# A change to a kernel

A Trainium2 kernel in raw Bass for eight cores. Each change is traced through the code before it is run; then its result is given, and at the end why.

## The inputs

From the reference program:

~~~python
kernel_name = 'mk_macaron_d1_jaxref_1024_bb3f45'
def setup_inputs(seed: int = 0):
    np.random.seed(seed)
    _w = jnp.asarray
    def _L0_attn_setup():
        import jax, jax.numpy as jnp
        import numpy as np
        B, S, E, H = (4, 4096, 1024, 16)
        D = E // H
        def _xavier(key, out_f, in_f):
            lim = float(np.sqrt(6.0 / (in_f + out_f)))
            return jax.random.uniform(key, (out_f, in_f), jnp.float32, -lim, lim)
        def _feature_map(t):
            return jax.nn.elu(t) + 1.0
        key = jax.random.key(seed)
        ks = jax.random.split(key, 9)
        x = jax.random.normal(ks[0], (B, S, E), jnp.float32)
        Wq = _xavier(ks[1], E, E)
        Wk = _xavier(ks[2], E, E)
        Wv = _xavier(ks[3], E, E)
        Wo = _xavier(ks[4], E, E)
        bq = jnp.zeros((E,), jnp.float32)
        bk = jnp.zeros((E,), jnp.float32)
        bv = jnp.zeros((E,), jnp.float32)
        bo = jnp.zeros((E,), jnp.float32)
        return {'x': x, 'Wq': Wq, 'bq': bq, 'Wk': Wk, 'bk': bk, 'Wv': Wv, 'bv': bv, 'Wo': Wo, 'bo': bo}
    _L0_attn_in = _L0_attn_setup()
    def _L0_ffn_setup():
        import jax, jax.numpy as jnp
        import numpy as np
        DIM = 1024
        MOE_HID = 512
        SHARED_HID = 2048
        N_EXPERTS = 16
        TOP_K = 2
        NORM_TOPK_PROB = True
        key = jax.random.key(seed)
        ks = jax.random.split(key, 9)
        s = 0.02
        x = jax.random.normal(ks[0], (2, 1024, DIM), dtype=jnp.float32)
        Wg = jax.random.normal(ks[1], (N_EXPERTS, DIM), dtype=jnp.float32) * s
        We_gate = jax.random.normal(ks[2], (N_EXPERTS, MOE_HID, DIM), dtype=jnp.float32) * s
        We_up = jax.random.normal(ks[3], (N_EXPERTS, MOE_HID, DIM), dtype=jnp.float32) * s
        We_down = jax.random.normal(ks[4], (N_EXPERTS, DIM, MOE_HID), dtype=jnp.float32) * s
        Ws_gate = jax.random.normal(ks[5], (SHARED_HID, DIM), dtype=jnp.float32) * s
        Ws_up = jax.random.normal(ks[6], (SHARED_HID, DIM), dtype=jnp.float32) * s
        Ws_down = jax.random.normal(ks[7], (DIM, SHARED_HID), dtype=jnp.float32) * s
        Wsg = jax.random.normal(ks[8], (1, DIM), dtype=jnp.float32) * s
        return {'x': x, 'Wg': Wg, 'We_gate': We_gate, 'We_up': We_up, 'We_down': We_down, 'Ws_gate': Ws_gate, 'Ws_up': Ws_up, 'Ws_down': Ws_down, 'Wsg': Wsg}
    _L0_ffn_in = _L0_ffn_setup()
    _d = {
        "L0_attn_x": _L0_attn_in["x"],
        "L0_attn_Wq": _L0_attn_in["Wq"],
        "L0_attn_bq": _L0_attn_in["bq"],
        "L0_attn_Wk": _L0_attn_in["Wk"],
        "L0_attn_bk": _L0_attn_in["bk"],
        "L0_attn_Wv": _L0_attn_in["Wv"],
        "L0_attn_bv": _L0_attn_in["bv"],
        "L0_attn_Wo": _L0_attn_in["Wo"],
        "L0_attn_bo": _L0_attn_in["bo"],
        "L0_ffn_Wg": _L0_ffn_in["Wg"],
        "L0_ffn_We_gate": _L0_ffn_in["We_gate"],
        "L0_ffn_We_up": _L0_ffn_in["We_up"],
        "L0_ffn_We_down": _L0_ffn_in["We_down"],
        "L0_ffn_Ws_gate": _L0_ffn_in["Ws_gate"],
        "L0_ffn_Ws_up": _L0_ffn_in["Ws_up"],
        "L0_ffn_Ws_down": _L0_ffn_in["Ws_down"],
        "L0_ffn_Wsg": _L0_ffn_in["Wsg"],
    }
    _x0 = _d["L0_attn_x"]
    _d["L0_attn_x"] = jax.random.normal(jax.random.fold_in(jax.random.key(seed), 1), (8, 2048, 1024), dtype=_x0.dtype)
    del _x0
    return _d
~~~

## The kernel

This version passes the check below. Parts that the changes do not touch are left out, as marked.

~~~python
import numpy as np
from contextlib import ExitStack
import concourse.bass as bass
import concourse.mybir as mybir
from concourse.bass_utils import run_bass_kernel_spmd
F32 = mybir.dt.float32
BF16 = mybir.dt.bfloat16
I32 = mybir.dt.int32
AF = mybir.ActivationFunctionType
ALU = mybir.AluOpType
AX = mybir.AxisListType
D = 1024
T = 2048
KC = D // 128
NCH = T // 128
HID = 512
NEXP = 16
# ... lines 18 to 20 left out
LANES = 3
STEPS = 16
NSLOT = LANES * STEPS
NROW = NSLOT * 128
# ... lines 25 to 37 stand in the diff
    Wq_d = nc.dram_tensor("Wq_d", [128, KC * D], F32, kind="ExternalInput")
    Wk_d = nc.dram_tensor("Wk_d", [128, KC * D], F32, kind="ExternalInput")
    Wv_d = nc.dram_tensor("Wv_d", [128, KC * D], F32, kind="ExternalInput")
    Wo_d = nc.dram_tensor("Wo_d", [128, KC * D], F32, kind="ExternalInput")
    bq_d = nc.dram_tensor("bq_d", [128, KC], F32, kind="ExternalInput")
    bk_d = nc.dram_tensor("bk_d", [1, D], F32, kind="ExternalInput")
    bv_d = nc.dram_tensor("bv_d", [1, D], F32, kind="ExternalInput")
    bo_d = nc.dram_tensor("bo_d", [1, D], F32, kind="ExternalInput")
    wg_d = nc.dram_tensor("wg_d", [128, KC * 17], F32, kind="ExternalInput")
    WgA = nc.dram_tensor("WgA", [NEXP * 128, 4096], F32, kind="ExternalInput")
    WuA = nc.dram_tensor("WuA", [NEXP * 128, 4096], F32, kind="ExternalInput")
    WdA = nc.dram_tensor("WdA", [NEXP * 128, 4096], F32, kind="ExternalInput")
# ... lines 50 to 56 stand in the diff
    R1 = 16512
    R2 = R1 + 65536
    W3 = R2 + 32768
    SS = W3 + 73728
    WK = SS + 16384
    def at(name, off, shape, dtype=F32):
        return nc.alloc_sbuf_tensor_at(name, shape, dtype, offset=off)
    hsh = at("hsh", R1, [128, 16, T], BF16)
    xnTa = at("xnTa", R1, [128, KC, T], BF16)
    xn_tok = at("xn_tok", R1 + 32768, [128, NCH, D], BF16)
# ... lines 67 to 69 left out
    wgt = [at(f"wgt{l}", W3 + 24576 * l, [128, 4096], BF16) for l in range(LANES)]
    wup = [at(f"wup{l}", W3 + 24576 * l + 8192, [128, 4096], BF16) for l in range(LANES)]
    wdn = [at(f"wdn{l}", W3 + 24576 * l + 16384, [128, 4096], BF16) for l in range(LANES)]
# ... lines 73 to 81 left out
    Qf = [at(f"Qf{i}", W3 + 8192 * i, [128, KC, 512], BF16) for i in range(2)]
    x1r = [at(f"x1r{i}", W3 + 32768 + 4096 * i, [128, D]) for i in range(3)]
    Mw = at("Mw", W3 + 49152, [128, KC, D], BF16)
    KVTbd = at("KVTbd", W3 + 65536, [128, KC, 128], BF16)
    esel = at("esel", W3 + 67584, [16, KC * 128], BF16)
# ... lines 87 to 99 stand in the diff
    oh1 = at("oh1", WK + 3136, [128, 256])
    oh2 = at("oh2", WK + 4160, [128, 256])
    rM = at("rM", WK + 5184, [128, 272], BF16)
    rk = at("rk", WK + 5728, [128, 272])
    rT = at("rT", WK + 6816, [128, 256])
    cmp = at("cmp", WK + 7840, [128, 768])
    m1 = at("m1", WK + 10912, [128, 16])
    m2 = at("m2", WK + 10976, [128, 16])
    mx = at("mx", WK + 11040, [128, 16])
    nb = at("nb", WK + 11104, [128, 16])
    be = at("be", WK + 11168, [128, 16])
    bs = at("bs", WK + 11232, [128, 16])
# ... lines 112 to 117 stand in the diff
    kt = [at(f"kt{i}", WK + 4096 + 2048 * i, [128, 512]) for i in range(2)]
    kr = [at(f"kr{i}", WK + 8192 + 1024 * i, [128, 512], BF16) for i in range(2)]
    ke = [at(f"ke{i}", WK + 10240 + 1024 * i, [128, 512], BF16) for i in range(2)]
    Ksb = [at(f"Ksb{i}", WK + 12288 + 2048 * i, [128, D], BF16) for i in range(2)]
    Vsb = [at(f"Vsb{i}", WK + 16384 + 2048 * i, [128, D], BF16) for i in range(2)]
# ... lines 123 to 125 left out
    CO = WK + 21504
    identb = at("identb", CO, [128, 128], BF16)
# ... lines 128 to 130 left out
    posi = at("posi", CO + 1056, [128, 32], I32)
# ... lines 132 to 134 left out
    iotaB = at("iotaB", CO + 1504, [128, 48])
    iotaP = at("iotaP", CO + 1696, [128, 1])
# ... lines 137 to 141 left out
    sc = at("sc", CO + 2144, [128, 32])
    s2c = at("s2c", CO + 2272, [128, 16])
    mv = at("mv", CO + 2336, [128, NCH, 2])
    ve = at("ve", CO + 2464, [128, NCH])
    rs = at("rs", CO + 2528, [128, NCH])
# ... lines 147 to 152 stand in the diff
        htb = pb[3][:, :].bitcast(BF16)
        def sem(name):
# ... lines 155 to 171 stand in the diff
        s_sg, s_su, s_ssl, s_hs, s_sd = sem("s_sg"), sem("s_su"), sem("s_ssl"), sem("s_hs"), sem("s_sd")
        s_ex, s_scr, s_xa, s_xb, s_x1 = sem("s_ex"), sem("s_scr"), sem("s_xa"), sem("s_xb"), sem("s_x1")
        s_k, s_kt, s_kr, s_kn, s_ke, s_kf = sem("s_k"), sem("s_kt"), sem("s_kr"), sem("s_kn"), sem("s_ke"), sem("s_kf")
        s_v, s_vv, s_kv, s_ka, s_khl = sem("s_v"), sem("s_vv"), sem("s_kv"), sem("s_ka"), sem("s_khl")
        s_ks, s_ksm, s_kvt, s_m, s_ma, s_md = sem("s_ks"), sem("s_ksm"), sem("s_kvt"), sem("s_m"), sem("s_ma"), sem("s_md")
        s_q, s_qr, s_qn, s_qe, s_qf = sem("s_q"), sem("s_qr"), sem("s_qn"), sem("s_qe"), sem("s_qf")
        s_den, s_da, s_rbf, s_r, s_qz = sem("s_den"), sem("s_da"), sem("s_rbf"), sem("s_r"), sem("s_qz")
        s_o, s_xo, s_x2 = sem("s_o"), sem("s_xo"), sem("s_x2")
        block = ctx.enter_context(nc.Block())
        def wait(e, s, v):
            if v > 0:
                e.wait_ge(s, v)
        def half(ap, n):
            return ap[:, n * 512:(n + 1) * 512]
        def ch(c):
            return slice(c * 128, (c + 1) * 128)
        def over_e(tile, ncol, n):
            return bass.AP(tile, 0, [[tile.shape[1], 128], [1, ncol], [0, n]])
        def over_c(tile, n, ncol):
            return bass.AP(tile, 0, [[tile.shape[1], 128], [0, n], [1, ncol]])
# ... lines 192 to 197 stand in the diff
                i = n * 16 + c
                src = xn1[c % 2] if n == 1 else xn_tok[:, c, :]
                e.wait_ge(s_nx, i + 1)
                wait(e, s_xe, i)
                if n == 0 and c == 0:
                    e.wait_ge(s_c, 9)
                if n == 1 and c == 0:
                    e.wait_ge(s_bxe, NSLOT)
# ... lines 206 to 208 left out
            def lg(f, c):
                e.wait_ge(s_xe, LNF[f] * 16 + c + 1)
                if c == 0 and f == 0:
                    e.wait_ge(d_wg, 16)
# ... lines 213 to 218 left out
            def rank(f):
                e.wait_ge(s_rt, f * NRT + 16)
                if f == 1:
                    e.wait_ge(s_x2, 32)
                e.matmul(pb[4][:, 0:272], trib[:, :], rM[:, :], start=True, stop=False)
                for c in range(NCH):
                    m = e.matmul(bass.AP(pb[4], (c + 1) * 16, [[512, 128], [16, 16 - c], [1, 16]]), onesb[:, :],
# ... lines 226 to 231 stand in the diff
                e.wait_ge(d_ss[j % 4], 16 * (f * 4 + j // 4 + 1))
                wait(e, s_ssl, u)
                if u == 64:
                    e.wait_ge(s_da, 4)
                    e.wait_ge(s_qz, 32)
                for kc in range(KC):
                    m = e.matmul(pb[6][:, :], ss[j % 4][:, ch(kc)], xnT[:, kc, t * 512:(t + 1) * 512],
                                 start=(kc == 0), stop=(kc == KC - 1))
                m.then_inc(s_sg, 1)
                wait(e, s_hs, u)
                for kc in range(KC):
                    m = e.matmul(pb[7][:, :], ss[j % 4][:, ch(8 + kc)], xnT[:, kc, t * 512:(t + 1) * 512],
                                 start=(kc == 0), stop=(kc == KC - 1))
# ... lines 245 to 288 stand in the diff
            def hid_t(f, p):
                g = f * NSLOT + p
                e.wait_ge(s_h, g + 1)
                wait(e, s_hte, g)
                if p == 0:
                    e.wait_ge(s_rt, f * NRT + 1)
                for hc in range(4):
# ... lines 296 to 302 stand in the diff
                    gate_up(f, p)
                    if p + 1 < NSLOT:
                        bxt(f, p + 1)
# ... lines 306 to 315 left out
            def sh_down(f, c):
# ... lines 317 to 320 left out
                elif c == 1:
                    e.wait_ge(s_y0, NSLOT * (f + 1))
# ... lines 323 to 519 left out
        def _(e):
            def evac(n, c):
# ... lines 522 to 528 left out
                e.activation(dst[:, :, ch(c)], xtb.rearrange("p (k q) -> p k q", q=128), AF.Copy).then_inc(s_xe, 1)
            def s_silu(f, s):
                u = f * 64 + s
                e.wait_ge(s_sg, u + 1)
                wait(e, s_hs, u)
                e.activation(ssg[:, :], pb[6][:, :], AF.Silu).then_inc(s_ssl, 1)
            def blocks(f):
                for s in range(S_ROUTE[f] + 2, S_PRE[f]):
                    s_silu(f, s)
                e.wait_ge(s_rt, NRT * (f + 1))
                for p in range(-1, NSLOT + 1):
                    g = f * NSLOT + p
                    if 0 <= p < NSLOT:
                        e.wait_ge(s_g, g + 1)
                        wait(e, s_h, g)
# ... lines 544 to 551 stand in the diff
                        wait(e, d_ys[(p - 1) % 2], 16 * (f * 24 + (p - 1) // 2))
                        e.activation(half(ysb[(p - 1) % 2], 0), pb[4][:, :], AF.Copy).then_inc(s_y0, 1)
                    if 0 <= p < NSLOT:
                        for s in range(s_first(f, p), s_first(f, p + 1)):
                            s_silu(f, s)
                wait(e, s_scr, 8 * f)
                e.activation(ex[:, 0:16], dl[:, :], AF.Exp).then_inc(s_ex, 1)
                e.activation(ex[:, 16:32], l16[:, :], AF.Exp, scale=-1.0).then_inc(s_ex, 1)
            def key_map(c):
                for n in range(2):
                    i = 2 * c + n
                    e.wait_ge(s_kt, i + 1)
                    wait(e, s_kf, i - 1)
# ... lines 565 to 569 left out
            def query_map(t, qc):
                q = t * 8 + qc
                if q == 0:
                    e.wait_ge(s_kf, 32)
                    e.wait_ge(s_ke, 32)
                    e.wait_ge(s_nbq, 1)
                e.wait_ge(s_q, q + 1)
                wait(e, s_qf, q - 1)
                e.activation(kr[q % 2][:, :], pb[q % 2][:, :], AF.Relu, bias=bq[:, qc:qc + 1]).then_inc(s_qr, 1)
                wait(e, s_qe, q - 1)
                e.activation(kt[q % 2][:, :], pb[q % 2][:, :], AF.Relu, bias=nbq[:, qc:qc + 1],
                             scale=-1.0).then_inc(s_qn, 1)
                e.wait_ge(s_qn, q + 1)
                e.activation(ke[q % 2][:, :], kt[q % 2][:, :], AF.Exp, scale=-1.0).then_inc(s_qe, 1)
# ... lines 584 to 594 stand in the diff
            for c in range(NCH):
                evac(1, c)
                key_map(c)
# ... lines 598 to 625 left out
        def _(e):
# ... lines 627 to 636 left out
            def norm(n, c, src):
                i = n * 16 + c
                e.wait_ge(s_rs, i + 1)
                if n == 1:
                    if c == 0:
                        e.wait_ge(d_ys[0], 16 * 24)
                        e.wait_ge(d_ys[1], 16 * 24)
# ... lines 644 to 650 left out
                e.tensor_scalar(dst, src[:, :], mv[:, c, 0:1], rs[:, c:c + 1],
                                op0=ALU.subtract, op1=ALU.mult).then_inc(s_nx, 1)
            def s_mul(f, s):
                u = f * 64 + s
                j, t = SUNIT[s]
# ... lines 656 to 662 stand in the diff
            def route(f):
                b = f * NRT
                e.wait_ge(s_lg, f * 16 + 16)
                if f == 1:
# ... lines 667 to 672 left out
                    e.wait_ge(s_ex, 2)
                    e.wait_ge(s_scr, 8)
                    e.wait_ge(d_yg[0], 16 * 11)
# ... lines 676 to 686 stand in the diff
                e.tensor_copy(l16[:, :], bass.AP(rL, 16, [[272, 128], [17, 16]])).then_inc(s_rt, 1)
                e.tensor_reduce(m1[:, :], L3, axis=AX.X, op=ALU.max).then_inc(s_rt, 1)
                e.wait_ge(s_rt, b + 3)
                e.tensor_tensor(v3(rA, 16, 16), L3, over_e(m1, 16, 16), op=ALU.is_equal).then_inc(s_rt, 1)
                e.wait_ge(s_rt, b + 4)
                e.tensor_tensor(v3(rB, 16, 16), v3(rA, 16, 16), over_c(iotaD, 16, 16),
                                op=ALU.mult).then_inc(s_rt, 1)
                e.wait_ge(s_rt, b + 5)
                e.tensor_reduce(mx[:, :], v3(rB, 16, 16), axis=AX.X, op=ALU.max).then_inc(s_rt, 1)
                e.wait_ge(s_rt, b + 6)
                e.tensor_tensor(v3(oh1, 16, 16), v3(rB, 16, 16), over_e(mx, 16, 16),
                                op=ALU.is_equal).then_inc(s_rt, 1)
                e.wait_ge(s_rt, b + 7)
                e.scalar_tensor_tensor(v3(rA, 16, 16), v3(oh1, 16, 16), -BIG, L3,
                                       op0=ALU.mult, op1=ALU.add).then_inc(s_rt, 1)
                s_mul(f, S_ROUTE[f])
                e.wait_ge(s_rt, b + 8)
                e.tensor_reduce(m2[:, :], v3(rA, 16, 16), axis=AX.X, op=ALU.max).then_inc(s_rt, 1)
# ... lines 705 to 723 left out
                e.tensor_tensor(v3(cmp, 16, 16), bass.AP(rk, 256, [[272, 128], [1, 16], [0, 16]]),
                                over_c(iotaJ, 16, 16), op=ALU.is_gt).then_inc(s_rt, 1)
                e.wait_ge(s_rt, b + 18)
                e.tensor_reduce(nb[:, :], v3(cmp, 16, 16), axis=AX.X, op=ALU.add).then_inc(s_rt, 1)
# ... lines 728 to 731 left out
                e.tensor_tensor(bs[:, :], be[:, :], nb[:, :], op=ALU.subtract).then_inc(s_rt, 1)
                e.wait_ge(s_rt, b + 21)
                e.scalar_tensor_tensor(v3(rT, 16, 16), over_c(bs, 16, 16), 128.0,
                                       bass.AP(rk, 0, [[272, 128], [16, 16], [1, 16]]),
                                       op0=ALU.mult, op1=ALU.add).then_inc(s_rt, 1)
                e.wait_ge(s_rt, b + 22)
                e.tensor_tensor(rA[:, :], oh1[:, :], rT[:, :], op=ALU.mult).then_inc(s_rt, 1)
                e.tensor_tensor(rB[:, :], oh2[:, :], rT[:, :], op=ALU.mult).then_inc(s_rt, 1)
                e.wait_ge(s_rt, b + 23)
                e.tensor_reduce(posf[:, 0:16], v3(rA, 16, 16), axis=AX.X, op=ALU.add).then_inc(s_rt, 1)
                e.wait_ge(s_rt, b + 24)
# ... lines 743 to 767 stand in the diff
                    g = f * NSLOT + p
                    if p < NSLOT:
                        e.wait_ge(s_sl, g + 1)
                        e.wait_ge(s_u, g + 1)
                        wait(e, s_ht, g)
                        e.tensor_mul(ht[:, :], sg[:, :], pb[1][:, :]).then_inc(s_h, 1)
                    if p >= 1:
                        e.wait_ge(s_d, 2 * (g - 1) + 2)
                        wait(e, d_ys[(p - 1) % 2], 16 * (f * 24 + (p - 1) // 2))
# ... lines 777 to 784 stand in the diff
                b = 8 * f
                e.wait_ge(s_ex, 2 * f + 2)
                if f:
                    e.wait_ge(s_x1, 32)
                e.tensor_scalar(ex1[:, :], ex[:, :], 1.0, None, op0=ALU.add).then_inc(s_scr, 1)
# ... lines 790 to 792 left out
                e.tensor_scalar(sc[:, :], ex1[:, :], 0.5, None, op0=ALU.mult).then_inc(s_scr, 1)
                e.wait_ge(s_scr, b + 3)
                e.tensor_tensor(s2c[:, :], sc[:, 0:16], ex[:, 0:16], op=ALU.mult).then_inc(s_scr, 5)
                e.wait_ge(s_scr, b + 8)
            def combine_routed(f, c):
                y = f * 32 + 2 * c
                e.wait_ge(d_xr[f][c % 3], 16 * (c // 3 + 1))
                e.wait_ge(d_yg[y % 3], 16 * (y // 3 + 1))
                e.scalar_tensor_tensor(xin[c % 3][:, :], yg[y % 3][:, :], sc[:, c:c + 1], xin[c % 3][:, :],
                                       op0=ALU.mult, op1=ALU.add).then_inc(s_xa, 1)
# ... lines 803 to 959 left out
        def _(e):
# ... lines 961 to 969 left out
            def load_ss(f, j):
                if f == 0 and j >= 4:
                    s = 12 + j - 4 if j < 8 else 4 * (j - 4) + 3
                    e.wait_ge(s_su, s + 1)
                if f == 1 and j < 4:
                    e.wait_ge(s_k, 32)
                if f == 1 and j >= 4:
                    s = 12 + j - 4 if j < 8 else 4 * (j - 4) + 3
                    e.wait_ge(s_su, 64 + s + 1)
                e.dma_start(ss[j % 4][:, :], Ss_d[j, :, :]).then_inc(d_ss[j % 4], 16)
            def fetch(dst, table, b, s):
                e.indirect_dma_start(out=dst[:, :], out_offset=None, in_=table[:, :],
                                     in_offset=bass.IndirectOffsetOnAxis(ap=idx[:, b:b + 1], axis=0),
                                     bounds_check=last_row, oob_is_err=False).then_inc(s, 16)
            def load_gate(f, p):
                l = p % LANES
                if p >= LANES:
                    e.wait_ge(s_g, f * NSLOT + p - LANES + 1)
                fetch(wgt[l], WgA, blk(p), d_gt[l])
            def load_up(f, p):
                l = p % LANES
                if p >= LANES:
                    e.wait_ge(s_u, f * NSLOT + p - LANES + 1)
                fetch(wup[l], WuA, blk(p), d_up[l])
            def load_down(f, p):
                l = p % LANES
# ... lines 996 to 1059 stand in the diff
                        e.dma_start(wsd[:, :], Wsd_d[:, :]).then_inc(d_wsd, 16)
                        if f == 0:
                            e.dma_start(wk.rearrange("p k o -> p (k o)"), Wk_d[:, :]).then_inc(d_wk, 16)
            def gather(f, q):
                y = f * 32 + q
                c, k = q // 2, q % 2
                if q == 0:
                    e.wait_ge(s_d, 2 * NSLOT * (f + 1))
                    e.wait_ge(d_ys[0], 16 * 24 * (f + 1))
                    e.wait_ge(d_ys[1], 16 * 24 * (f + 1))
# ... lines 1070 to 1074 left out
                e.indirect_dma_start(out=yg[y % 3][:, :], out_offset=None, in_=y_d[:, :],
                                     in_offset=bass.IndirectOffsetOnAxis(ap=posi[:, i:i + 1], axis=0)
                                     ).then_inc(d_yg[y % 3], 16)
            e.memset(identb[:, :], 0.0).then_inc(s_c, 1)
            e.memset(onesb[:, :], 1.0).then_inc(s_c, 1)
            e.memset(mhalf[:, :], -0.5).then_inc(s_c, 1)
            e.dma_start(wg.rearrange("p k g -> p (k g)"), wg_d[:, :]).then_inc(d_wg, 16)
            e.wait_ge(s_c, 2)
            e.affine_select(out=identb[:, :], in_=identb[:, :], compare_op=ALU.not_equal, fill=1.0, base=0,
# ... lines 1084 to 1103 stand in the diff
            for q in range(3):
                gather(0, q)
            e.dma_start(wq.rearrange("p k o -> p (k o)"), Wq_d[:, :]).then_inc(d_wq, 16)
            def kacc(c):
# ... lines 1108 to 1110 left out
                else:
                    e.wait_ge(s_ka, c)
                    e.tensor_tensor(Kacc[:, :], Kacc[:, :], Ksb[c % 2][:, :], op=ALU.add).then_inc(s_ka, 1)
# ... lines 1114 to 1130 left out
            e.affine_select(out=bass.AP(esel, 0, [[KC * 128, 16], [128, KC], [64, 2], [1, 64]]),
                            in_=bass.AP(esel, 0, [[KC * 128, 16], [128, KC], [64, 2], [1, 64]]),
                            compare_op=ALU.not_equal, fill=1.0, base=0,
                            pattern=[[-2, KC], [-1, 2], [0, 64]], channel_multiplier=1).then_inc(s_es, 1)
# ... lines 1135 to 1139 left out
            e.tensor_tensor(kslo[:, :], Kacc[:, :], kshi[:, :], op=ALU.subtract).then_inc(s_khl, 1)
            e.wait_ge(s_kv, 16)
            e.memset(ksmat[:, :, :], 0.0).then_inc(s_z0, 1)
            for j in range(4):
                load_ss(1, j)
            def resid_bias(c):
                e.wait_ge(d_x1r[c % 3], 16 * (c // 3 + 1))
                e.tensor_tensor(x1r[c % 3][:, :], x1r[c % 3][:, :], bob[:, :], op=ALU.add).then_inc(s_xo, 1)
            for c in range(3):
                resid_bias(c)
            for c in range(NCH):
# ... lines 1151 to 1186 stand in the diff
                e.dma_start(xin[c][:, :], x_in[c * 128:(c + 1) * 128, :]).then_inc(d_xr[0][c], 16)
            e.dma_start(bkb[:, :], bass.AP(bk_d, 0, [[0, 128], [1, D]])).then_inc(d_bo, 16)
            e.dma_start(bvb[:, :], bass.AP(bv_d, 0, [[0, 128], [1, D]])).then_inc(d_bo, 16)
            e.dma_start(bob[:, :], bass.AP(bo_d, 0, [[0, 128], [1, D]])).then_inc(d_bo, 16)
            for c in range(NCH):
                e.wait_ge(s_x1, 2 * c + 2)
                e.dma_start(x1_d[c * 128:(c + 1) * 128, :], xin[c % 3][:, :]).then_inc(d_xst[c % 3], 16)
                if c + 3 < NCH:
                    e.wait_ge(d_xst[c % 3], 16 * (c // 3 + 1))
                    e.wait_ge(s_nx, 16 + c + 1)
# ... lines 1197 to 1201 left out
            e.wait_ge(s_khl, 2)
            for c in range(3):
                e.dma_start(x1r[c][:, :], x1_d[c * 128:(c + 1) * 128, :]).then_inc(d_x1r[c], 16)
# ... lines 1205 to 1213 stand in the diff
            for i in range(3):
                e.wait_ge(d_x2s[i], 16 * ((18 - i) // 3))
            for c in range(3):
# ... lines 1217 to 1226 left out
def _stage(inputs):
# ... lines 1228 to 1240 left out
    shared = {
# ... lines 1242 to 1270 left out
~~~

## The check

Each version is built for the chip and then run in the instruction-level simulator with its race detector on. The run must end, and the outputs must be finite and agree with the reference within bounds. A version can fail by a data race, a semaphore race, a deadlock, NaN or inf, wrong values, a read of memory that it has not written, or a refusal by the build. The simulator fills memory that was never written with NaN and refuses most reads of bytes that still belong to an earlier tile.

## Change 1, to the kernel above

~~~diff
--- before.py
+++ after.py
@@ -25,13 +25,14 @@
 SKIP = 65536.0
 SUNIT = [(s % 4, s // 4) if s < 16 else (s // 4, s % 4) for s in range(64)]
 S_ROUTE = (12, 3)
-S_PRE = (26, 20)
-S_SLOT = ([3, 2] + [1] * 33 + [0] * 13, [3, 2] + [1] * 39 + [0] * 7)
-NRT = 35
+S_PRE = (20, 13)
+S_SLOT = ([2] * 6 + [1] * 32 + [0] * 10, [2] * 13 + [1] * 25 + [0] * 10)
+NRT = 46
 def s_first(f, p):
     return S_PRE[f] + sum(S_SLOT[f][:p])
 def blk(p):
-    return (p % LANES) * STEPS + p // LANES
+    step = p // LANES
+    return (step, NSLOT - 1 - step, STEPS + step)[p % LANES]
 def build():
     nc = bass.Bass("TRN2", target_bir_lowering=False)
     x_in = nc.dram_tensor("x_in", [T, D], F32, kind="ExternalInput")
@@ -50,7 +51,7 @@
     Ss_d = nc.dram_tensor("Ss_d", [16, 128, 2048], F32, kind="ExternalInput")
     Wsd_d = nc.dram_tensor("Wsd_d", [128, 16 * D], F32, kind="ExternalInput")
     out = nc.dram_tensor("out", [T, D], F32, kind="ExternalOutput")
-    xs_d = nc.dram_tensor("xs_d", [NROW, D], BF16)
+    xn_d = nc.dram_tensor("xn_d", [T, D], BF16)
     y_d = nc.dram_tensor("y_d", [NROW, D], F32)
     x1_d = nc.dram_tensor("x1_d", [T, D], F32)
     x2_d = nc.dram_tensor("x2_d", [T, D], F32)
@@ -87,13 +88,13 @@
     ss = [at(f"ss{i}", SS + 4096 * i, [128, 2048], BF16) for i in range(4)]
     wk = at("wk", SS, [128, KC, D], BF16)
     ysb = [at(f"ysb{i}", WK + 4096 * i, [128, D]) for i in range(2)]
-    hT = [at(f"hT{i}", WK + 8192 + 1024 * i, [128, 512], BF16) for i in range(2)]
-    ht = at("ht", WK + 10240, [128, 512], BF16)
-    sg = at("sg", WK + 11264, [128, 512], BF16)
-    xgT = [at(f"xgT{i}", WK + 12288 + 2048 * i, [128, KC, 128], BF16) for i in range(2)]
-    xg = [at(f"xg{i}", WK + 16384 + 2048 * i, [128, D], BF16) for i in range(2)]
-    ssg = at("ssg", WK + 20480, [128, 512], BF16)
-    zt = at("zt", WK + 16384, [128, D], BF16)
+    hT = at("hT", WK + 8192, [128, 512], BF16)
+    ht = at("ht", WK + 9216, [128, 512], BF16)
+    sg = at("sg", WK + 10240, [128, 512], BF16)
+    xgT = at("xgT", WK + 11264, [128, KC, 128], BF16)
+    xg = [at(f"xg{i}", WK + 13312 + 2048 * i, [128, D], BF16) for i in range(3)]
+    ssg = at("ssg", WK + 19456, [128, 512], BF16)
+    iotaC = at("iotaC", WK + 20992, [128, 32])
     rL = at("rL", WK, [128, 17 * 16])
     rA = at("rA", WK + 1088, [128, 256])
     rB = at("rB", WK + 2112, [128, 256])
@@ -112,6 +113,13 @@
     eb = at("eb", WK + 11296, [128, 48])
     same = at("same", WK + 11488, [128, 48])
     posf = at("posf", WK + 11680, [128, 32])
+    rowf = at("rowf", WK + 11808, [128, 32])
+    blkf = at("blkf", WK + 11936, [128, 32])
+    blki = at("blki", WK + 12064, [128, 32], I32)
+    rowA = at("rowA", W3 + 49152, [128, 32, 128], BF16)
+    blkB = at("blkB", W3 + 57344, [128, 32, 96], BF16)
+    blkE = at("blkE", W3 + 63488, [128, 32, 48], BF16)
+    iotaR = at("iotaR", W3 + 66560, [128, 128])
     xn1 = [at(f"xn1_{i}", WK + 2048 * i, [128, D], BF16) for i in range(2)]
     kshi = at("kshi", WK, [128, D], BF16)
     kslo = at("kslo", WK + 2048, [128, D], BF16)
@@ -147,6 +155,7 @@
     st = [at(f"st{i}", CO + 2592 + 64 * i, [128, 2, 6]) for i in range(2)]
     bq = at("bq", CO + 2720, [128, KC])
     nbq = at("nbq", CO + 2752, [128, KC])
+    tok = at("tok", CO - 256, [128, 48], I32)
     with ExitStack() as ctx:
         pb = [ctx.enter_context(nc.psum_tensor(f"pb{i}", [128, 512], F32)) for i in range(8)]
         xtb = pb[2][:, :].bitcast(BF16)
@@ -155,17 +164,19 @@
             return ctx.enter_context(nc.semaphore(name))
         def sems(name, n):
             return [sem(f"{name}{i}") for i in range(n)]
-        d_wg, d_sc, d_z, d_bq, d_bo = sem("d_wg"), sem("d_sc"), sem("d_z"), sem("d_bq"), sem("d_bo")
+        d_wg, d_bq, d_bo = sem("d_wg"), sem("d_bq"), sem("d_bo")
+        d_xn = sem("d_xn")
         d_ss, d_gt, d_up, d_dn = sems("d_ss", 4), sems("d_gt", 3), sems("d_up", 3), sems("d_dn", 3)
         d_wsd, d_wk, d_wv, d_wq, d_wo = sem("d_wsd"), sem("d_wk"), sem("d_wv"), sem("d_wq"), sem("d_wo")
         d_yg, d_xin = sems("d_yg", 3), sems("d_xin", 6)
         d_xr = [sems("d_xra", 3), sems("d_xrb", 3)]
         d_xst, d_x1r, d_x2s, d_out = sems("d_xst", 3), sems("d_x1r", 3), sems("d_x2s", 3), sems("d_out", 3)
-        d_xg, d_ys = sems("d_xg", 2), sems("d_ys", 2)
-        s_c, s_nbq, s_zt, s_es, s_z0 = sem("s_c"), sem("s_nbq"), sem("s_zt"), sem("s_es"), sem("s_z0")
+        d_xg, d_ys = sems("d_xg", 3), sems("d_ys", 2)
+        s_c, s_nbq, s_es, s_z0 = sem("s_c"), sem("s_nbq"), sem("s_es"), sem("s_z0")
         s_bn, s_mv, s_ve, s_rs = sem("s_bn"), sem("s_mv"), sem("s_ve"), sem("s_rs")
         s_nx, s_xt, s_xe = sem("s_nx"), sem("s_xt"), sem("s_xe")
         s_lg, s_rt, s_rk = sem("s_lg"), sem("s_rt"), sem("s_rk")
+        s_ir, s_bh, s_tk = sem("s_ir"), sem("s_bh"), sem("s_tk")
         s_bx, s_bxe, s_g, s_u, s_sl = sem("s_bx"), sem("s_bxe"), sem("s_g"), sem("s_u"), sem("s_sl")
         s_h, s_ht, s_hte, s_d = sem("s_h"), sem("s_ht"), sem("s_hte"), sem("s_d")
         s_y0, s_y1 = sem("s_y0"), sem("s_y1")
@@ -192,6 +203,10 @@
         def v3(tile, a, b):
             return bass.AP(tile, 0, [[tile.shape[1], 128], [b, a], [1, b]])
         LNF = (0, 2)
+        def landed(f, l, step):
+            if l == 0:
+                return 16 * (f * (STEPS + 1) + step + 2)
+            return 16 * (f * STEPS + step + 1)
         @block.tensor
         def _(e):
             def xt(n, c):
@@ -226,6 +241,12 @@
                                  bass.AP(rM, c * 16, [[272, 128], [0, 16 - c], [1, 16]]),
                                  start=False, stop=(c == NCH - 1))
                 m.then_inc(s_rk, 1)
+            def row_list(f):
+                e.wait_ge(s_rt, f * NRT + 33)
+                e.wait_ge(s_bh, f + 1)
+                for i in range(32):
+                    m = e.matmul(pb[5][:, 0:96], rowA[:, i, :], blkB[:, i, :], start=(i == 0), stop=(i == 31))
+                m.then_inc(s_tk, 1)
             def shared(f, s):
                 u = f * 64 + s
                 j, t = SUNIT[s]
@@ -245,44 +266,44 @@
                 m.then_inc(s_su, 1)
             def bxt(f, p):
                 g = f * NSLOT + p
-                e.wait_ge(d_xg[p % 2], 16 * (f * 24 + p // 2 + 1))
+                e.wait_ge(d_xg[p % 3], 16 * (f * 16 + p // 3 + 1))
                 wait(e, s_bxe, g)
                 if p == 0:
                     e.wait_ge(s_xe, LNF[f] * 16 + 16)
                 for kc in range(KC):
-                    m = e.transpose(xtb[:, ch(kc)], xg[p % 2][:, ch(kc)], identb[:, :])
+                    m = e.transpose(xtb[:, ch(kc)], xg[p % 3][:, ch(kc)], identb[:, :])
                 m.then_inc(s_bx, 1)
             def gate_up(f, p):
                 g = f * NSLOT + p
                 l, step = p % LANES, p // LANES
                 e.wait_ge(s_bxe, g + 1)
-                e.wait_ge(d_gt[l], 16 * (f * STEPS + step + 1))
+                e.wait_ge(d_gt[l], landed(f, l, step))
                 wait(e, s_sl, g)
                 if f and p == 0:
                     e.wait_ge(s_qn, 32)
                 for kc in range(KC):
-                    m = e.matmul(pb[0][:, :], xgT[p % 2][:, kc, :], half(wgt[l], kc),
+                    m = e.matmul(pb[0][:, :], xgT[:, kc, :], half(wgt[l], kc),
                                  start=(kc == 0), stop=(kc == KC - 1))
                 m.then_inc(s_g, 1)
-                e.wait_ge(d_up[l], 16 * (f * STEPS + step + 1))
+                e.wait_ge(d_up[l], landed(f, l, step))
                 wait(e, s_h, g)
                 for kc in range(KC):
-                    m = e.matmul(pb[1][:, :], xgT[p % 2][:, kc, :], half(wup[l], kc),
+                    m = e.matmul(pb[1][:, :], xgT[:, kc, :], half(wup[l], kc),
                                  start=(kc == 0), stop=(kc == KC - 1))
                 m.then_inc(s_u, 1)
             def down(f, p):
                 g = f * NSLOT + p
                 l, step = p % LANES, p // LANES
                 e.wait_ge(s_hte, g + 1)
-                e.wait_ge(d_dn[l], 16 * (f * STEPS + step + 1))
+                e.wait_ge(d_dn[l], landed(f, l, step))
                 if p == 0:
-                    e.wait_ge(s_rt, f * NRT + 17)
+                    e.wait_ge(s_rt, f * NRT + 46)
                 wait(e, s_y0, g)
                 for n in range(2):
                     if n == 1:
                         wait(e, s_y1, g)
                     for hc in range(4):
-                        m = e.matmul(pb[4 + n][:, :], hT[p % 2][:, ch(hc)],
+                        m = e.matmul(pb[4 + n][:, :], hT[:, ch(hc)],
                                      wdn[l][:, hc * 1024 + n * 512:hc * 1024 + n * 512 + 512],
                                      start=(hc == 0), stop=(hc == 3))
                     m.then_inc(s_d, 1)
@@ -296,7 +317,10 @@
                     m = e.transpose(htb[:, ch(hc)], ht[:, ch(hc)], identb[:, :])
                 m.then_inc(s_ht, 1)
             def blocks(f):
-                for s in range(S_ROUTE[f] + 2, S_PRE[f]):
+                for s in range(S_ROUTE[f] + 2, S_ROUTE[f] + 4):
+                    shared(f, s)
+                row_list(f)
+                for s in range(S_ROUTE[f] + 4, S_PRE[f]):
                     shared(f, s)
                 bxt(f, 0)
                 for p in range(NSLOT):
@@ -544,8 +568,8 @@
                         e.activation(sg[:, :], pb[0][:, :], AF.Silu).then_inc(s_sl, 1)
                     if p + 1 < NSLOT:
                         e.wait_ge(s_bx, g + 2)
-                        wait(e, s_u, g)
-                        e.activation(xgT[(p + 1) % 2][:, :, :], xtb.rearrange("p (k q) -> p k q", q=128),
+                        wait(e, s_u, g + 1)
+                        e.activation(xgT[:, :, :], xtb.rearrange("p (k q) -> p k q", q=128),
                                      AF.Copy).then_inc(s_bxe, 1)
                     if p >= 1:
                         e.wait_ge(s_d, 2 * (g - 1) + 1)
@@ -584,11 +608,6 @@
             for t in range(4):
                 for i in range(4):
                     evac(0, 4 * t + i)
-                    if t == 1 and i < 3:
-                        if i == 0:
-                            e.wait_ge(s_zt, 1)
-                        e.dma_start(bass.AP(xs_d, i * 16 * 128 * D, [[D, 128], [128 * D, 16], [1, D]]),
-                                    bass.AP(zt, 0, [[D, 128], [0, 16], [1, D]])).then_inc(d_z, 16)
                 for i in range(4 if t < 3 else 2):
                     s_silu(0, 4 * t + i)
             blocks(0)
@@ -656,7 +675,7 @@
                 if u == 64:
                     e.wait_ge(s_q, 32)
                 if s == 32:
-                    e.wait_ge(d_sc, 512 * (f + 1))
+                    e.wait_ge(d_xn, 256 * (f + 1))
                 e.wait_ge(s_su, u + 1)
                 e.wait_ge(s_ssl, u + 1)
                 e.tensor_mul(hsh[:, j, t * 512:(t + 1) * 512], ssg[:, :], pb[7][:, :]).then_inc(s_hs, 1)
@@ -676,11 +695,12 @@
                     e.wait_ge(d_yg[1], 16 * 11)
                     e.wait_ge(d_yg[2], 16 * 10)
                     for l in range(LANES):
-                        e.wait_ge(d_gt[l], 16 * STEPS)
-                        e.wait_ge(d_up[l], 16 * STEPS)
-                        e.wait_ge(d_dn[l], 16 * STEPS)
+                        e.wait_ge(d_gt[l], landed(0, l, STEPS - 1))
+                        e.wait_ge(d_up[l], landed(0, l, STEPS - 1))
+                        e.wait_ge(d_dn[l], landed(0, l, STEPS - 1))
+                        e.wait_ge(d_xg[l], 16 * STEPS)
                 else:
-                    e.wait_ge(s_c, 9)
+                    e.wait_ge(s_c, 10)
                 L3 = bass.AP(rL, 0, [[272, 128], [17, 16], [1, 16]])
                 e.tensor_copy(rL[:, :], pb[3][:, 0:272]).then_inc(s_rt, 1)
                 e.wait_ge(s_rt, b + 1)
@@ -743,25 +763,53 @@
                 e.tensor_reduce(posf[:, 16:32], v3(rB, 16, 16), axis=AX.X, op=ALU.add).then_inc(s_rt, 1)
                 e.wait_ge(s_rt, b + 26)
                 e.tensor_copy(posi[:, :], posf[:, :]).then_inc(s_rt, 1)
-                e.tensor_tensor(v3(cmp, 48, 16), over_e(iotaB, 48, 16), over_c(be, 48, 16),
+                e.wait_ge(s_rt, b + 27)
+                e.tensor_scalar(blki[:, :], posi[:, :], -128, None, op0=ALU.bitwise_and).then_inc(s_rt, 1)
+                e.wait_ge(s_rt, b + 28)
+                e.tensor_copy(blkf[:, :], blki[:, :]).then_inc(s_rt, 1)
+                e.wait_ge(s_rt, b + 29)
+                e.tensor_tensor(rowf[:, :], posf[:, :], blkf[:, :], op=ALU.subtract).then_inc(s_rt, 1)
+                e.wait_ge(s_rt, b + 30)
+                wait(e, s_tk, f)
+                wait(e, s_bh, f)
+                e.tensor_tensor(blkE[:, :, :], over_c(iotaB, 32, 48), over_e(blkf, 32, 48),
+                                op=ALU.is_equal).then_inc(s_rt, 1)
+                e.wait_ge(s_rt, b + 31)
+                e.tensor_scalar(blkB[:, :, 0:48], blkE[:, :, :], iotaP[:, 0:1], None,
+                                op0=ALU.mult).then_inc(s_rt, 1)
+                e.wait_ge(s_ir, f + 1)
+                e.tensor_tensor(rowA[:, :, :], over_c(iotaR, 32, 128), over_e(rowf, 32, 128),
+                                op=ALU.is_equal).then_inc(s_rt, 1)
+                s_mul(f, S_ROUTE[f] + 2)
+                e.tensor_scalar(bs[:, :], be[:, :], 128.0, None, op0=ALU.mult).then_inc(s_rt, 1)
+                e.wait_ge(s_rt, b + 34)
+                e.tensor_tensor(v3(cmp, 48, 16), over_e(iotaB, 48, 16), over_c(bs, 48, 16),
                                 op=ALU.is_ge).then_inc(s_rt, 1)
-                e.wait_ge(s_rt, b + 28)
+                e.wait_ge(s_rt, b + 35)
                 e.tensor_reduce(eb[:, :], v3(cmp, 48, 16), axis=AX.X, op=ALU.add).then_inc(s_rt, 1)
-                e.wait_ge(s_rt, b + 29)
+                e.wait_ge(s_rt, b + 36)
                 e.tensor_scalar_min(eb[:, :], eb[:, :], 15.0).then_inc(s_rt, 1)
-                e.wait_ge(s_rt, b + 30)
-                e.tensor_tensor(same[:, 1:48], eb[:, 1:48], eb[:, 0:47], op=ALU.is_equal).then_inc(s_rt, 1)
-                e.wait_ge(s_rt, b + 31)
-                e.memset(bass.AP(same, 0, [[48, 128], [STEPS, LANES]]), 0.0).then_inc(s_rt, 1)
+                e.wait_ge(s_rt, b + 37)
+                e.tensor_tensor(same[:, 1:32], eb[:, 1:32], eb[:, 0:31], op=ALU.is_equal).then_inc(s_rt, 1)
+                e.tensor_scalar(same[:, 0:1], eb[:, 0:1], 0.0, None, op0=ALU.is_equal).then_inc(s_rt, 1)
+                e.tensor_tensor(same[:, 32:47], eb[:, 32:47], eb[:, 33:48], op=ALU.is_equal).then_inc(s_rt, 1)
+                e.wait_ge(s_rt, b + 38)
+                e.memset(bass.AP(same, 16, [[48, 128], [31, 2]]), 0.0).then_inc(s_rt, 1)
+                e.wait_ge(s_rt, b + 41)
                 e.tensor_scalar(eb[:, :], eb[:, :], 128.0, iotaP[:, 0:1], op0=ALU.mult,
                                 op1=ALU.add).then_inc(s_rt, 1)
-                e.wait_ge(s_rt, b + 33)
+                e.wait_ge(s_rt, b + 42)
                 e.scalar_tensor_tensor(eb[:, :], same[:, :], SKIP, eb[:, :], op0=ALU.mult,
                                        op1=ALU.add).then_inc(s_rt, 1)
-                e.wait_ge(s_rt, b + 34)
+                e.wait_ge(s_rt, b + 43)
                 e.tensor_copy(idx[:, :], eb[:, :]).then_inc(s_rt, 1)
+                s_mul(f, S_ROUTE[f] + 3)
+                e.wait_ge(s_tk, f + 1)
+                e.tensor_scalar(same[:, :], pb[5][:, 48:96], 128.0, None, op0=ALU.mult).then_inc(s_rt, 1)
+                e.wait_ge(s_rt, b + 45)
+                e.tensor_tensor(tok[:, :], same[:, :], pb[5][:, 0:48], op=ALU.add).then_inc(s_rt, 1)
             def blocks(f):
-                for s in range(S_ROUTE[f] + 2, S_PRE[f]):
+                for s in range(S_ROUTE[f] + 4, S_PRE[f]):
                     s_mul(f, s)
                 e.wait_ge(s_rt, NRT * (f + 1))
                 for p in range(NSLOT + 1):
@@ -777,8 +825,8 @@
                         e.tensor_copy(half(ysb[(p - 1) % 2], 1), pb[5][:, :]).then_inc(s_y1, 1)
                     if p < NSLOT:
                         e.wait_ge(s_ht, g + 1)
-                        wait(e, s_d, 2 * (g - 1))
-                        e.tensor_copy(hT[p % 2][:, :], htb[:, 0:512]).then_inc(s_hte, 1)
+                        wait(e, s_d, 2 * g)
+                        e.tensor_copy(hT[:, :], htb[:, 0:512]).then_inc(s_hte, 1)
                         for s in range(s_first(f, p), s_first(f, p + 1)):
                             s_mul(f, s)
             def scores(f):
@@ -996,64 +1044,70 @@
                 if p >= LANES:
                     e.wait_ge(s_d, 2 * (f * NSLOT + p - LANES + 1))
                 fetch(wdn[l], WdA, blk(p), d_dn[l])
-            def scatter(k, c):
-                i = k * 16 + c
-                e.indirect_dma_start(out=xs_d[:, :], out_offset=bass.IndirectOffsetOnAxis(ap=posi[:, i:i + 1], axis=0),
-                                     in_=xn_tok[:, c, :], in_offset=None).then_inc(d_sc, 16)
-            def ss_after(f, p):
-                lo = 0 if p < 0 else s_first(f, p)
-                hi = s_first(f, p + 1)
+            def rows_in(f, p):
+                if p >= LANES:
+                    e.wait_ge(s_bx, f * NSLOT + p - LANES + 1)
+                b = blk(p)
+                e.indirect_dma_start(out=xg[p % 3][:, :], out_offset=None, in_=xn_d[:, :],
+                                     in_offset=bass.IndirectOffsetOnAxis(ap=tok[:, b:b + 1], axis=0)
+                                     ).then_inc(d_xg[p % 3], 16)
+            def first_experts(part):
+                if part == 0:
+                    e.dma_start(wgt[0][:, :], WgA[0:128, :]).then_inc(d_gt[0], 16)
+                    e.dma_start(wup[0][:, :], WuA[0:128, :]).then_inc(d_up[0], 16)
+                if part == 1:
+                    e.dma_start(wdn[0][:, :], WdA[0:128, :]).then_inc(d_dn[0], 16)
+                    e.dma_start(wgt[1][:, :], WgA[1920:2048, :]).then_inc(d_gt[1], 16)
+                if part == 2:
+                    e.dma_start(wup[1][:, :], WuA[1920:2048, :]).then_inc(d_up[1], 16)
+                    e.dma_start(wdn[1][:, :], WdA[1920:2048, :]).then_inc(d_dn[1], 16)
+            def ss_after(f, lo, hi):
                 for s in range(lo, hi):
                     j, t = SUNIT[s]
                     if t == 3 and j + 4 < 16:
                         load_ss(f, j + 4)
             def dispatch(f):
-                e.wait_ge(s_nx, LNF[f] * 16 + 16)
-                e.wait_ge(s_rt, f * NRT + 27)
-                if f == 0:
-                    e.wait_ge(d_z, 48)
-                else:
-                    e.wait_ge(s_bx, NSLOT)
-                for c in range(8):
-                    scatter(0, c)
-                e.wait_ge(s_rt, f * NRT + 35)
-                if f == 1:
-                    e.wait_ge(s_o, 32)
-                    e.wait_ge(s_q, 32)
-                load_gate(f, 0)
-                for c in range(8, 16):
-                    scatter(0, c)
-                load_up(f, 0)
-                for c in range(8):
-                    scatter(1, c)
-                load_down(f, 0)
-                for c in range(8, 16):
-                    scatter(1, c)
-                load_gate(f, 1)
-                if f == 1:
-                    for i in range(3):
-                        e.wait_ge(d_x2s[i], 16 * ((18 - i) // 3))
-                    e.wait_ge(s_nx, 48)
-                load_up(f, 1)
-                load_down(f, 1)
                 if f == 1:
                     e.wait_ge(s_m, 16)
                     e.wait_ge(s_r, 32)
+                    e.wait_ge(s_o, 32)
+                else:
+                    e.wait_ge(s_nx, 16)
+                e.iota(iotaR[:, :], pattern=[[1, 128]], base=0, channel_multiplier=0,
+                       allow_small_or_imprecise_dtypes=True).then_inc(s_ir, 1)
+                e.wait_ge(s_rt, f * NRT + 31)
+                e.tensor_tensor(blkB[:, :, 48:96], blkE[:, :, :], over_e(iotaC, 32, 48),
+                                op=ALU.mult).then_inc(s_bh, 1)
+                if f == 0:
+                    ss_after(f, 0, 14)
+                e.wait_ge(s_rt, f * NRT + 46)
+                e.wait_ge(d_xn, 256 * (f + 1))
+                for p in range(LANES):
+                    rows_in(f, p)
+                e.wait_ge(d_gt[0], 16 * (f * (STEPS + 1) + 1))
+                load_gate(f, 0)
+                e.wait_ge(d_up[0], 16 * (f * (STEPS + 1) + 1))
+                load_up(f, 0)
+                e.wait_ge(d_dn[0], 16 * (f * (STEPS + 1) + 1))
+                load_down(f, 0)
+                e.wait_ge(s_bh, f + 1)
                 load_gate(f, 2)
                 load_up(f, 2)
-                ss_after(f, -1)
+                ss_after(f, 14 if f == 0 else 0, 16)
                 load_down(f, 2)
+                ss_after(f, 16, S_PRE[f])
             def blocks(f):
                 dispatch(f)
                 sent = False
                 for p in range(NSLOT):
                     if p + LANES < NSLOT:
+                        rows_in(f, p + LANES)
                         load_gate(f, p + LANES)
                         load_up(f, p + LANES)
                     if p >= 1 and p + LANES - 1 < NSLOT:
                         load_down(f, p + LANES - 1)
                     if p >= 1:
-                        ss_after(f, p - 1)
+                        ss_after(f, s_first(f, p - 1), s_first(f, p))
                     if s_first(f, p) == 64 and not sent:
                         sent = True
                         e.wait_ge(s_su, 64 * (f + 1))
@@ -1084,20 +1138,24 @@
                             pattern=[[-1, 128]], channel_multiplier=1).then_inc(s_c, 1)
             e.affine_select(out=trib[:, :], in_=onesb[:, :], compare_op=ALU.is_gt, fill=0.0, base=0,
                             pattern=[[1, 128]], channel_multiplier=-1).then_inc(s_c, 1)
-            for j in range(4):
-                load_ss(0, j)
+            load_ss(0, 0)
             e.iota(iotaD[:, :], pattern=[[-1, 16]], base=16, channel_multiplier=0,
                    allow_small_or_imprecise_dtypes=True).then_inc(s_c, 1)
             e.iota(iotaJ[:, :], pattern=[[128, 16]], base=0, channel_multiplier=0,
                    allow_small_or_imprecise_dtypes=True).then_inc(s_c, 1)
-            e.iota(iotaB[:, :], pattern=[[1, 48]], base=0, channel_multiplier=0,
+            e.iota(iotaB[:, :], pattern=[[128, 48]], base=0, channel_multiplier=0,
                    allow_small_or_imprecise_dtypes=True).then_inc(s_c, 1)
             e.iota(iotaP[:, :], pattern=[[0, 1]], base=0, channel_multiplier=1,
                    allow_small_or_imprecise_dtypes=True).then_inc(s_c, 1)
-            e.memset(zt[:, :], 0.0).then_inc(s_zt, 1)
-            e.wait_ge(s_c, 9)
+            e.iota(iotaC[:, :], pattern=[[0, 2], [1, 16]], base=0, channel_multiplier=0,
+                   allow_small_or_imprecise_dtypes=True).then_inc(s_c, 1)
+            e.wait_ge(s_c, 10)
             for c in range(NCH):
                 rstd(0, c)
+                if c in (1, 3, 5):
+                    load_ss(0, (c + 1) // 2)
+                if c in (7, 9, 11):
+                    first_experts((c - 7) // 2)
             blocks(0)
             e.wait_ge(s_u, NSLOT)
             e.dma_start(wv.rearrange("p k o -> p (k o)"), Wv_d[:, :]).then_inc(d_wv, 16)
@@ -1151,36 +1209,43 @@
                 rstd(2, c)
                 if c + 3 < NCH:
                     resid_bias(c + 3)
+                if c == 8:
+                    e.wait_ge(s_q, 32)
+                    first_experts(1)
+            e.wait_ge(s_o, 32)
+            first_experts(0)
+            for i in range(3):
+                e.wait_ge(d_x2s[i], 16 * ((18 - i) // 3))
+            e.wait_ge(s_nx, 48)
+            first_experts(2)
             blocks(1)
             for q in range(32):
                 gather(1, q)
         @block.sync
         def _(e):
             def blocks(f):
-                e.wait_ge(d_sc, 512 * (f + 1))
-                e.wait_ge(s_rt, NRT * (f + 1))
-                for p in range(2):
-                    e.dma_start(xg[p][:, :], xs_d[blk(p) * 128:(blk(p) + 1) * 128, :]).then_inc(d_xg[p], 16)
-                for p in range(NSLOT + 2):
+                for p in range(NSLOT):
                     g = f * NSLOT + p
-                    if p + 2 < NSLOT:
-                        b = blk(p + 2)
-                        e.wait_ge(s_bx, g + 1)
-                        e.dma_start(xg[p % 2][:, :], xs_d[b * 128:(b + 1) * 128, :]).then_inc(d_xg[p % 2], 16)
-                    if p >= 2:
-                        b = blk(p - 2)
-                        e.wait_ge(s_y0, g - 1)
-                        e.wait_ge(s_y1, g - 1)
-                        if f and p < 4:
-                            e.wait_ge(d_yg[p % 2], 16 * 11)
-                            e.wait_ge(d_yg[2], 16 * 10)
-                        e.dma_start(y_d[b * 128:(b + 1) * 128, :], ysb[p % 2][:, :]).then_inc(d_ys[p % 2], 16)
+                    b = blk(p)
+                    e.wait_ge(s_y0, g + 1)
+                    e.wait_ge(s_y1, g + 1)
+                    if f and p < 2:
+                        e.wait_ge(d_yg[p], 16 * 11)
+                        e.wait_ge(d_yg[2], 16 * 10)
+                    e.dma_start(y_d[b * 128:(b + 1) * 128, :], ysb[p % 2][:, :]).then_inc(d_ys[p % 2], 16)
+            def rows_out(c):
+                e.dma_start(xn_d[c * 128:(c + 1) * 128, :], xn_tok[:, c, :]).then_inc(d_xn, 16)
             e.dma_start(xin6[0][:, :], x_in[0:128, :]).then_inc(d_xin[0], 16)
             e.dma_start(bq[:, :], bq_d[:, :]).then_inc(d_bq, 16)
             for c in range(1, NCH):
                 if c >= 6:
                     e.wait_ge(s_nx, c - 5)
                 e.dma_start(xin6[c % 6][:, :], x_in[c * 128:(c + 1) * 128, :]).then_inc(d_xin[c % 6], 16)
+                if c >= 6:
+                    rows_out(c - 6)
+            for c in range(NCH - 6, NCH):
+                e.wait_ge(s_nx, c + 1)
+                rows_out(c)
             blocks(0)
             e.wait_ge(s_d, 2 * NSLOT)
             for c in range(3):
@@ -1205,9 +1270,13 @@
             for c in range(NCH):
                 e.wait_ge(s_x2, 2 * c + 2)
                 e.dma_start(x2_d[c * 128:(c + 1) * 128, :], x1r[c % 3][:, :]).then_inc(d_x2s[c % 3], 16)
+                e.wait_ge(s_nx, 32 + c + 1)
+                if c == 0:
+                    for l in range(LANES):
+                        e.wait_ge(d_xg[l], 16 * STEPS)
+                rows_out(c)
                 if c + 3 < NCH:
                     e.wait_ge(d_x2s[c % 3], 16 * (c // 3 + 1))
-                    e.wait_ge(s_nx, 32 + c + 1)
                     e.dma_start(x1r[c % 3][:, :], x1_d[(c + 3) * 128:(c + 4) * 128, :]).then_inc(d_x1r[c % 3], 16)
             blocks(1)
             e.wait_ge(s_d, 4 * NSLOT)
~~~

### Trace

1. The hunks in order.
 - Constants: `S_PRE` (20, 13), new `S_SLOT`, `NRT = 46`, and `blk(p)` as (step, 47-step, 16+step).
 - DRAM: `xs_d` becomes `xn_d`.
 - WK: single `hT` and `xgT`, three `xg`, `ssg` moved, `iotaC` new. `rowf/blkf/blki` in WK, `rowA/blkB/blkE/iotaR` in lane 2 of W3, `tok` at CO-256.
 - Semaphores: `d_xn`, `s_ir`, `s_bh`, `s_tk` added, third `d_xg`; `d_sc`, `d_z`, `s_zt` removed. `landed` counts 17 loads per pass for lane 0.
 - PE: `row_list` into `pb[5]`, new lane waits, single `xgT`/`hT`.
 - ACT: zero-fill DMAs gone, `xgT` wait changed.
 - DVE: `d_xn` wait, 46-step route, `tok`, new split of `s_mul`.
 - Pool: `rows_in`, `first_experts`, `ss_after(f, lo, hi)`, new `dispatch`, `iotaB` times 128, staggered `load_ss`.
 - SP: `rows_out`, block rows no longer loaded here.

2. Constants. `S_SLOT[0]` has 6+32+10 = 48 entries and sums to 12+32 = 44; 20+44 = 64. `S_SLOT[1]` has 13+25+10 = 48 and sums to 26+25 = 51; 13+51 = 64. Both close.

3. Bytes. `xg` is WK+13312..19456, `ssg` ..20480, `iotaC` 20992..21120, `tok` 21248..21440, CO at 21504. No overlap among printed names. Lines 123 to 125 are left out, so their use of WK is not judged. `rowA` W3+49152..57344, `blkB` ..63488, `blkE` ..66560, `iotaR` ..67072: all inside lane 2.

4. Is lane 2 refilled while those helpers are still read? `load_gate(f, 2)` follows `e.wait_ge(s_rt, f * NRT + 46)`, and DVE reaches step 45 only after `e.wait_ge(s_tk, f + 1)`, when PE has read `rowA` and `blkB`. `blkE`'s Pool reader is covered by `e.wait_ge(s_bh, f + 1)`. In pass 1 `blkE` lies over `Mw`/`KVTbd`; route(1) waits for all logits, the last of which PE issues after the projections, and the Trainium skill's TensorE page states that matmuls complete in program order. Closed.

5. Route count: `posi` 27, `blki` 28, `blkf` 29, `rowf` 30, `blkE` 31, `blkB` 32, `rowA` 33, `bs` 34, `cmp` 35, `eb` 36, min 37, three `same` writes 38 to 40, memset 41, `eb` 42 and 43, `idx` 44, `same` 45, `tok` 46. It matches `NRT`. The memset touches columns 16 and 47: column 16 was written by step 38, which is waited for; column 47 belongs to no other write.

6. Does `row_list` give the token? Index i = k*16+c; `blkB` low half holds p, high half holds c, so `tok` = 128c+p. Values up to 127 are exact in bf16. Empty rows give token 0, in bounds. Each of the two DVE reads of `pb[5]` takes one PSUM input. `down` waits for 46 before reusing `pb[5]`. The integer `bitwise_and` with -128 has int32 input and output; the vector page allows raw-bit immediates.

7. Weights. Lane 0 starts with expert 0, and `same[0]` skips if block 0 is expert 0. Lane 1 starts at block 47; at most 32+15 blocks are used, so its expert is clamped to 15, rows 1920:2048. Lane 0 has 1+16 loads, lanes 1 and 2 have 16: `landed` agrees. Pool waits for `d_gt[0]`, `d_up[0]`, `d_dn[0]` before overwriting lane 0.

8. Single buffers. `xgT` for p+1 is written after `s_u` g+1, when gate_up(p) is done. `hT` is written after `s_d` 2g, when down(p-1) is done. `rows_in` for p≥3 waits `s_bx` p-2, which frees the `xg` slot. `rows_out(c)` in pass 1 waits `d_xg` 16*16 before `xn_d` is overwritten. Closed.

9. The early loads of `ss` at c = 1, 3, 5 and the early `s_q` 32 wait at c = 8 depend on DVE and PE order in left-out lines; no verdict from them.

10. `ss_after` in pass 0. Ranges: (0,14) loads j=4,5; (14,16) loads j=6,7; (16,20) loads j=8 at s=19; then p=1 takes (20,22). Every unit appears once.

11. `ss_after` in pass 1. The first call is skipped by `if f == 0`. Then `ss_after(f, 14 if f == 0 else 0, 16)` is (0,16): s=12,13,14,15 have t=3 and load j=4,5,6,7. The waits are `s_su` 77 to 80. Units 13 and 14 lie in slot 0 and 15 in slot 1; those slots need only rows 0 to 2 and weights already issued, so it ends. `ss_after(f, 16, S_PRE[f])` is (16,13), empty.

12. Does the block loop start after unit 15? At p=1 it calls `ss_after(f, s_first(f, p - 1), s_first(f, p))` = (`S_PRE[1]`, 13+2) = (13,15). s=13 is (1,3) and calls `load_ss(1,5)` again; s=14 is (2,3) and calls `load_ss(1,6)` again. At p=2 the range (15,17) repeats `load_ss(1,7)`. Three slabs are loaded twice.

13. Is the repeat ordered behind the first? `load_ss(1,5)` waits only `e.wait_ge(s_su, 64 + s + 1)` = 78, already met. Between the two issues Pool waits on `s_su`, `s_bx`, `s_g`, `s_u`, `s_d`, never on `d_ss[1]`. PE first waits for that landing in unit 20, in slot 3 (units 19, 20), whereas the repeat needs nothing of PE beyond unit 15 (`s_su` 80), behind down(0) (`s_d` 98), in slot 1. So no chain carries the first load's completion. The DMA page says that two DMAs on the same queue are not ordered; only the completion semaphore orders them. Both write all of `ss[1]`.

14. Further damage. PE's unit 20 waits `d_ss[1]` at 16*(4+1+1) = 96: pass 0 gives 64, j=1 gives 80, and either j=5 load can supply the rest. It may read `ss[1]` while the other copy is writing. For j=9 it waits 112, which the repeat already supplies, so PE can use slab 5 in place of slab 9. These are a semaphore race and then wrong values, both later than the overlapping write.

15. Forecast: the row-list path, lane counts and single buffers hold as printed. The fault is the repeated slab load in pass 1, certain on every schedule because the ranges are fixed at build. It is met first as two unordered DMA writes into `ss[1]`, a data race; the ambiguous `d_ss` wait comes next.

Verdict before the run: it fails with a data race (chance of passing: 4 in 100).

### Result

The version failed with a data race.

~~~text
RaceCondition: Single-core race (core 0)
WRITE(ss1_85) without proper synchronization with prior op WRITE(ss1_85) that updates d_ss1 to 96, but this WRITE only waited on d_ss1 >= 80. Both are SDMA packets (numbered per (queue, engine) ring, over the whole run, in the order their producers registered them): prior is packets on SWDGE queue 0 (qPoolDynamic) engines 0,1,2,3,4,5,6,7,8,9,10,11,12,13,14,15 (#268 on engine 0); current is packets on SWDGE queue 0 (qPoolDynamic) engines 0,1,2,3,4,5,6,7,8,9,10,11,12,13,14,15 (#279 on engine 0): same ring (engine 0), but no packet from #268 up to (not including) #279 carries DMB or WB, and a bit [cut]
Prior Instruction I-16586 :  PL DMACopy out=[dt.bfloat16@ss1_85_set:[[2048, 128], [1, 2048]]] in=[dt.float32@Ss_d_set+1310720:[[2048, 128], [1, 2048]]] queue=qPoolDynamic mode=Copy oob_is_err=True cce_op=AluOpType.bypass single_packet=False ant_dge_precooked=False  update:S[d_ss1]+=16
Current Instruction I-16609 :  PL DMACopy out=[dt.bfloat16@ss1_85_set:[[2048, 128], [1, 2048]]] in=[dt.float32@Ss_d_set+1310720:[[2048, 128], [1, 2048]]] queue=qPoolDynamic mode=Copy oob_is_err=True cce_op=AluOpType.bypass single_packet=False ant_dge_precooked=False  update:S[d_ss1]+=16
~~~

## Trying a fix

Steps 11 to 13 found this. Source offset 1310720 = 5*128*2048 is slab 5 in both instructions; the prior raises `d_ss1` to 96, while the current has only 80 behind it. Pass 1's dispatch range must end at `S_PRE[1]` = 13, so units 13 to 15 load once, in the slots.

~~~diff
--- before.py
+++ after.py
@@ -1094,5 +1094,5 @@
                 load_gate(f, 2)
                 load_up(f, 2)
-                ss_after(f, 14 if f == 0 else 0, 16)
+                ss_after(f, 14 if f == 0 else 0, min(16, S_PRE[f]))
                 load_down(f, 2)
                 ss_after(f, 16, S_PRE[f])
~~~

Pass 1 now covers (0,13), an empty (16,13), then (13,15) and (15,17) in the slots: slabs 4 to 7 load once. Slab 5 is issued at p=1 behind down(0) and unit 14, before unit 20 in slot 3 needs it, so no cycle arises. Pass 0 keeps (14,16) and (16,20). Every `d_ss` total becomes four per pass. The remaining risk is a later fault in pass 1, or in bytes of left-out lines, that this one hid. Chance of passing: 85 in 100.

The patched version passed the check.

The patched version passed, which bears out the doubled loads as the fault; it was not run on a chip. The patch cures it: each slab is again issued once, with no wait added and no part of the change given up. The forecast's "behind down(0) and unit 14" has two sources. Slab 5's own wait is for `s_su` 78, which is unit 13, but at p=1 Pool first passes `load_down(1, 3)`, which waits for `s_d` 98, down(0). That slab 5 also comes behind unit 14 rests on where PE runs slot 0's units, in left-out lines; slab 6 waits for unit 14 itself.

## Why change 1 failed

Rule (the Trainium skill's DMA page): a DMA's write is not ordered behind an earlier DMA's write merely because both are on one queue. A wait for the first one's full completion count before the second is issued, made by the issuing engine or carried to it through another engine's semaphore, orders them.

Before the change one call, `ss_after(f, -1)`, ran from 0 to `s_first(f, 0)`, and the block loop resumed from that same value, so no unit could be taken twice in either pass.

On a chip the two writes carry equal bytes, but the extra 16 lets PE's later `d_ss` waits pass early and read the wrong or unlanded slab; harm, not run.

The trace in hindsight. Steps 11 to 13 decided it, and they hold.

Two sentences are wider than the code. Step 3's "No overlap among printed names" holds among the names it lists, but `xg` shares bytes with the attention's `Ksb` and `Vsb`, and `ssg` with `Vsb`. Step 5's "column 47 belongs to no other write" holds only up to step 45 of the route, which rewrites all of `same`; its counts are right.

The result bears out step 13: no chain carries the first load's completion. Step 14's further damage, the surplus on `d_ss`, has no run of its own; the patched version lacks it, since the duplicates are gone. Step 9 left the early `load_ss` and `s_q` order to omitted lines; the patched version keeps those lines, which clears them in the simulator only.

To carry over. When a prefetch range is split between a prologue and a loop, check for every pass that the prologue's upper bound equals the loop's first index, above all where a constant bound is paired with a per-pass start.
